# A change to a kernel

A Trainium2 kernel in raw Bass. Each change is traced through the code before it is run; then its result is given, and at the end why.

## The inputs

The reference program's inputs, by name, type and shape:

~~~text
x: float32 [32, 8, 256, 256]
L0_conv_W1: float32 [71, 32]
L0_conv_b1: float32 [32]
L0_conv_W2: float32 [32, 8]
L0_conv_b2: float32 [8]
L1_conv_fc0_w: float32 [4, 10, 4]
L1_conv_fc0_b: float32 [40]
L1_conv_w_w: float32 [4, 4, 10, 10]
L1_conv_w_b: float32 [4, 40]
L1_conv_sp_w1: float32 [4, 4, 10, 10, 12, 12, 2]
L1_conv_sp_w2: float32 [4, 4, 10, 10, 12, 12, 2]
L1_conv_betas: float32 [4, 4]
L1_conv_fc1_w: float32 [4, 128, 10]
L1_conv_fc1_b: float32 [512]
L1_conv_fc2_w: float32 [4, 2, 128]
L1_conv_fc2_b: float32 [8]
~~~

## The kernel

This version passes the check below. Parts that the changes do not touch are left out, as marked.

~~~python
from contextlib import ExitStack
import numpy as np
import concourse.bass as bass
from concourse import mybir
from concourse.alu_op_type import AluOpType as ALU
F32 = mybir.dt.float32
ACT = mybir.ActivationFunctionType
C, H, W = 8, 256, 256
HID = 32
G, SC, WID = 4, 2, 10
CH = G * WID
LAYERS = 4
KX, KY = 24, 12
MODES = 2 * KY
FF = 128
PIX = H * W
ROW2 = 2 * W
# ... lines 18 to 23 stand in the diff
XROWS = 264
PART = YY * W
SLOT = 4 * PART
PU = YY // 2
# ... lines 28 to 33 left out
def row_modes():
    return np.concatenate([np.arange(KX // 2), np.arange(-KX // 2, 0)])
def part_row(c, k, y):
    return CROWS * c + YY * k + y if k < NBLK and YY * k + y < CROWS else None
def row_table(rows):
    out = np.zeros((len(rows), 3, KX))
    for p, row in enumerate(rows):
        if row is not None:
            turn = 2 * np.pi / H * row * row_modes()
            out[p] = np.cos(turn), np.sin(turn), -np.sin(turn)
    return out
def fourier_tables():
    ky = np.arange(KY)
    row = 2 * np.pi / H * np.outer(np.arange(H), row_modes())
    col = 2 * np.pi / W * np.outer(np.arange(W), ky)
# ... lines 49 to 55 stand in the diff
    rows = block_rows().reshape(-1) % H
    inv_row = np.zeros((128, rows.size))
    weight = np.where(ky == 0, 1.0, 2.0)[:, None] / (H * W)
    inv_col = np.zeros((128, W))
    for r in range(4):
        inv_row[32 * r:32 * r + KX] = (np.cos, np.sin)[r % 2](row[rows]).T
        inv_col[32 * r:32 * r + KY] = weight * c.T
        inv_col[32 * r + KY:32 * r + 2 * KY] = -weight * s.T
# ... lines 64 to 67 left out
def grid_rows():
    gx, gy = grid_axes()
    rows = np.zeros((20, PART))
    for c in range(4):
        rows[4 * c:4 * c + 3] = np.repeat(gx[np.minimum(block_rows()[c], H - 1)], W, axis=1)
        rows[4 * c + 3] = np.tile(gy, YY)
    return rows.astype(np.float32)
def grid_modes():
    gx, gy = (a.astype(np.float64) for a in grid_axes())
    modes = np.zeros((G, 32, 3, 2, KY, 2))
    for n, image in enumerate((np.outer(gx, np.ones(W)), np.outer(np.ones(H), gy), np.ones((H, W)))):
        f = np.fft.rfft2(image)[:, :KY]
        f = np.concatenate([f[:KX // 2], f[-KX // 2:]])
        modes[:, :KX, n, 0] = np.stack([f.real, -f.imag], -1)
        modes[:, :KX, n, 1] = np.stack([f.imag, f.real], -1)
    return modes.reshape(128, 3, 4 * KY).astype(np.float32)
def turn_columns():
    pick = np.zeros((4, 32, 2, 4 + 3, 32), np.float32)
    for a in range(4):
        for n in [a, 4, 5 + a // 2]:
            pick[a, :KX, 0, n, :KX] = np.eye(KX)
            pick[a, :KX, 1, n, :KX] = -np.eye(KX)
    return pick.reshape(128, 2 * 7 * 32)
def group_mean():
    g = (np.arange(128) % C) // SC
    to = np.stack([g, np.arange(128) // 32, np.arange(128) % 32 // (NBLK * SC)])
    return np.where(g[:, None, None] == to[None], G / 128.0, 0.0).astype(np.float32)
# ... lines 95 to 107 left out
def program(nc, nb, x, conv1_w, conv1_b, conv2_w, conv2_b, lift_t, lift_b, lift_g, mix_w, mix_b, spec_w, betas,
            fc1_w, fc1_b, fc2_w, fc2_b, fwd_row, turn_id, fwd_col, inv_row, inv_col, grid, gridf, gmean, signs, out):
    with ExitStack() as ctx:
        def sb(name, shape, dt=F32):
            return ctx.enter_context(nc.sbuf_tensor(name, shape, dt))
        def sem(name):
            return ctx.enter_context(nc.semaphore(name))
        x1_d = nc.dram_tensor("x1_d", [C, XROWS, W], F32, kind="Internal")
        scr_d = nc.dram_tensor("scr_d", [2048], F32, kind="Internal")
# ... lines 117 to 122 stand in the diff
        arena = work[:, 8192:14336]
        acts = work[:, 14336:18432]
        xt = arena[:, 2048:6144]
        act = [acts[:, 2048 * n:2048 * n + 2048] for n in range(2)]
        aboves = shifted[:, 0:NQ * W]
        belows = shifted[:, NQ * W:2 * NQ * W]
# ... lines 129 to 138 stand in the diff
        ring = [work[:, 12800 + 480 * n:13280 + 480 * n] for n in range(4)]
        fx = work[:, FX_AT:FX_AT + 96].rearrange("p (c f) -> p c f", c=SC)
        fs = work[:, FS_AT:FS_AT + 48]
        prod = [work[:, 1536 + 480 * n:2016 + 480 * n] for n in range(2)]
        acc = work[:, 2560:3040]
        rot = work[:, 4096:6656].rearrange("p (n c m) -> p n c m", n=CH // 2, c=4)
        keep = sb("keep", [128, 960])
        accl = keep[:, 0:480]
        wl = keep[:, 480:960].rearrange("p (n f) -> p n f", n=SC)
        wspec = sb("wspec", [128, WID * WID * MODES])
        xo = [arena[:, 0:2048], wspec[:, 0:2048]]
        gst = sb("gst", [128, 4, 32, YY])
        c1w = sb("c1w", [128, 3, 2 * HID]); c1b = sb("c1b", [128, 1]); c2w = sb("c2w", [128, 32]); c2b = sb("c2b", [128, 1])
        compw = sb("compw", [128, G, 32])
        mix13 = sb("mix13", [128, 2, 32]); mix2 = sb("mix2", [128, G, 32])
        power = sb("power", [128, 3])
# ... lines 155 to 162 stand in the diff
        PS = ctx.enter_context(nc.psum_tensor("PS", [128, 8, 512], F32))
        gnps = [PS[:, 3, 0:6], PS[:, 7, 0:6]]
        mean, variances, rstds = mv[:, 2:3], mv[:, 6:9], mv[:, 9:12]
        rstd, spectral_rstd, row_rstd = mv[:, 9:10], mv[:, 10:11], mv[:, 11:12]
        spectral_shift, lift_mean, lift_rstd, lift_shift = mv[:, 12:13], mv[:, 13:14], mv[:, 14:15], mv[:, 15:16]
        s_w = sem("weights_loaded"); s_set = sem("setup_vector"); s_sact = sem("setup_scalar")
        s_set0 = sem("setup_products"); s_out0 = sem("setup_spread"); s_back = sem("setup_spread_loaded")
        s_x = sem("x_loaded"); s_stin = sem("stats_in"); s_stps = sem("stats_summed"); s_var = sem("variance")
        s_rstd = sem("rstd"); s_z = sem("z_ready")
        s_cop = sem("conv_operand_loaded"); s_bank = sem("banks_free"); s_lp = sem("lift_factors"); s_lnorm = sem("lift_normalised")
# ... lines 173 to 186 stand in the diff
        OUT = sum(OUTS)
        LOADED = 16 * NQ
        OPERANDS = 16 * (2 * NQ + 2)
        LIFTED = 16 * (4 + 4)
        X1_CH = XROWS * W
# ... lines 192 to 197 stand in the diff
        mixw0 = arena[0:NBLK * CH, 40:40 + NBLK * CH]
        gridm = arena[:, 1280:1424].rearrange("p (n f) -> p n f", n=3)
        term = arena[:, 1424:1904].rearrange("p (c f) -> p c f", c=WID)
# ... lines 201 to 203 left out
        spread = arena[:, 2176 + 264:2176 + 280].rearrange("p (n g) -> p n g", n=LAYERS)
# ... lines 205 to 207 left out
        consts = [(c1b[:, :], conv1_b), (c2w[:, :], conv2_w), (c2b[:, :], conv2_b),
                  (liftt[:, CH - 16:32], lift_t[:, CH - 16:32]),
                  *[(liftt[:, k:CH - 16:NBLK], lift_t[:, C * k:C * k + C]) for k in range(NBLK)], (liftb, lift_b), (lg, lift_g), (gridm, gridf), (mixb, mix_b),
                  (mixw0, mix_w[:, 0, :]), (beta[:, :], betas), (f1b, fc1_b), (raw2, fc2_w), (f2b[:, :], fc2_b),
                  (rtab[:, :, :, :], fwd_row), (sums[:, :, :, :], turn_id), (fcol[:, :, :], fwd_col), (invr[:, :], inv_row),
                  (invc[:, :], inv_col), (gm[:, :, :], gmean), (inside[:, :], signs), (flat[:, :], gridf[:, 2, :])]
# ... lines 214 to 217 left out
        setup_f = work[:, 0:480].rearrange("p (c f) -> p c f", c=WID)
        setup_prod = [work[:, 480 + 480 * n:960 + 480 * n] for n in range(2)]
        setup_acc = work[:, 1440:1920]
        def group_of(a, n):
            return (a + 4 * n) // WID
        def pixel_bank(lay, u):
            return 0 if u == PU - 1 and lay < LAYERS - 1 else 4 * ((u + 1) % 2)
        def inverse_banks(t, engine):
            first, count = 4 * (t % 2), 4 if t < 2 else 2
# ... lines 227 to 234 left out
        def unit(u):
            return hmem[:, :].rearrange("p (s z) -> p s z", s=4)[:, :, u * ROW2:u * ROW2 + ROW2]
        block = ctx.enter_context(nc.Block())
        def combed(dram, start, rows, channel=PIX):
            return bass.AP(dram, start, [[W, rows], [channel, C], [1, W]])
        @block.sync
        def _(sp_):
            for dst, src in consts:
                sp_.dma_start(dst, src, allow_slow_non_contiguous=True).then_inc(s_w, 16)
# ... lines 244 to 251 left out
            sp_.dma_start(bass.AP(scr_d, 0, [[1, NBLK * CH], [1, 1]]), mixb[:, 0:1]).then_inc(s_out0, 16)
            for n in range(LAYERS):
                sp_.dma_start(bass.AP(scr_d, 128 + 128 * n, [[1, 128], [1, 1]]), fscale[:, n:n + 1]).then_inc(s_out0, 16)
            for g in range(G):
                sp_.dma_start(bass.AP(scr_d, 640 + FF * g, [[1, FF], [1, 1]]), f1b[:, g:g + 1]).then_inc(s_out0, 16)
            sp_.wait_ge(s_out0, 16 * (1 + LAYERS + G))
            for g in range(G):
                sp_.dma_start(bias0[32 * g:32 * g + 1, :], bass.AP(scr_d, WID * g, [[WID, 1], [1, WID]])).then_inc(s_back, 16)
# ... lines 260 to 267 left out
            def load(i, n):
                kind, q = divmod(n, NQ)
                at, cols = i * (C * PIX), slice(q * W, q * W + W)
                if kind == 0:
                    sp_.dma_start(xt[:, cols], combed(x, at + NQ * q * W, NQ)).then_inc(s_x, 16)
                elif kind == 1 and q == 0:
                    sp_.dma_start(aboves[C:128, cols], combed(x, at, NQ - 1)).then_inc(s_cop, 16)
                elif kind == 1:
                    sp_.dma_start(aboves[:, cols], combed(x, at + (NQ * q - 1) * W, NQ)).then_inc(s_cop, 16)
                elif kind == 2 and q == NQ - 1:
                    sp_.dma_start(belows[0:128 - C, cols], combed(x, at + (NQ * q + 1) * W, NQ - 1)).then_inc(s_cop, 16)
                elif kind == 2:
                    sp_.dma_start(belows[:, cols], combed(x, at + (NQ * q + 1) * W, NQ)).then_inc(s_cop, 16)
# ... lines 281 to 285 left out
            def image(i, following):
                sp_.wait_ge(s_fo, i * PU + HEAD_FO)
# ... lines 288 to 291 left out
                def lift(c):
                    sp_.wait_ge(s_x1st[c], (i + 1) * (16 * sum(1 for t in range(NQ) if part_of(t) == c)))
                    sp_.dma_start(lifted[32 * c:32 * c + NBLK * C, :],
                                  bass.AP(x1_d, CROWS * c * W, [[X1_CH, C], [YY * W, NBLK], [1, PART]])).then_inc(s_lift, 16)
                for u in range(UNITS):
                    sp_.wait_ge(s_x1, i * UNITS + (u + 1 + HEAD_X1))
# ... lines 298 to 303 left out
                sp_.wait_ge(s_out, i * OUT + HEAD_OUT)
                for l in range(1, LAYERS):
# ... lines 306 to 315 left out
                def rows_of(dram, start, channel, c, k, a, n):
                    return bass.AP(dram, start + (CROWS * c + YY * k + 2 * a) * W, [[channel, C], [1, n * W]])
                def residual(q):
                    a, b = PIECES[q]
                    for c in range(4):
                        for k in range(NBLK):
                            p, n = 32 * c + C * k, kept(k, a, b)
                            if n > 0:
                                sp_.dma_start(xo[q % 2][p:p + C, 0:n * W], rows_of(x1_d, 0, X1_CH, c, k, a, n)).then_inc(s_xr[q % 2], 16)
                def store(q):
                    a, b = PIECES[q]
                    sp_.wait_ge(s_fo, i * PU + (b + HEAD_FO))
                    for c in range(4):
                        for k in range(NBLK):
                            p, n = 32 * c + C * k, kept(k, a, b)
                            if n > 0:
# ... lines 332 to 337 stand in the diff
                    for n in range(PACE * u, min(PACE * u + PACE, PARTS)):
                        sp_.wait_ge(s_silu, i * (2 * FFP) + (24 * u + 4 * (n - PACE * u) + 1))
                        load(following, n)
                    if u + 1 == PIECES[0][1]:
                        store(0)
                        sp_.wait_ge(s_out, i * OUT + (OUTS[0] + HEAD_OUT))
                        residual(2)
                    elif u + 1 == PIECES[1][1]:
# ... lines 346 to 351 stand in the diff
            sp_.dma_start(bass.AP(x1_d, PIX, [[X1_CH, C], [1, X1_CH - PIX]]), lifted[0:C, 0:X1_CH - PIX]).then_inc(s_pad, 16)
            for n in range(PARTS):
                load(0, n)
            sp_.wait_ge(s_bo, 16 * G)
            for t in range(4):
                for l in range(LAYERS):
                    for g in range(G):
                        sp_.dma_start(biasn[32 * t:32 * t + 1, l, 5 * g:5 * g + 5, t % 2],
# ... lines 360 to 365 stand in the diff
            image(nb - 1, nb - 1)
            sp_.wait_ge(s_out, nb * OUT + HEAD_OUT)
        @block.tensor
        def _(pe):
            pe.wait_ge(s_w, LOADS)
            pe.wait_ge(s_set, 1)
            for c in range(4):
                nc.tensor.matmul(PS[32 * c:32 * c + 32, 0, 0:NBLK * CH], liftt, mixw0, start=True, stop=True,
                                 tile_position=(0, 32 * c))
            nc.tensor.matmul(PS[0:NBLK * CH, 1, 0:1], mixw0, liftb, start=True, stop=True).then_inc(s_set0, 1)
            pe.wait_ge(s_set, SETUP_V)
            pe.sem_inc(s_mm2, HEAD_MM2)
            def group_sum(n, r, at):
                pe.wait_ge(s_stin, at + (r + 1))
                for layout in range(3):
                    mm = nc.tensor.matmul(gnps[n][:, 2 * layout + r:2 * layout + r + 1], gm[:, layout, :], mv[:, 3 * r:3 * r + 1],
                                          start=True, stop=True)
                mm.then_inc(s_stps, 1)
# ... lines 384 to 390 stand in the diff
                    for t, rows in enumerate((above, below)):
                        for r in range(4):
                            to = PS[64 * t:64 * t + 64, bank + r, :].rearrange("p (y x) -> p y x", x=W)
                            mm = nc.tensor.matmul(to[:, :, lo:hi], c1w[32 * r:32 * r + 32, dx, :],
                                                  rows[32 * r:32 * r + 32, 2 * u:2 * u + 2, lo + dx - 1:hi + dx - 1],
                                                  start=dx == 1, stop=dx == 2, tile_position=(32 * r, 64 * t))
                    return mm
                def conv2(u):
                    pe.wait_ge(s_relu, i * UNITS + u + 1)
                    pe.wait_ge(s_relv, i * UNITS + u + 1)
                    for r in range(4):
                        mm = nc.tensor.matmul(PS[32 * r:32 * r + 32, 4 * (u % 2), :], c2w[:, :],
                                              hid[u % 2][:, r * 512:r * 512 + 512], start=True, stop=True,
                                              tile_position=(0, 32 * r))
                    mm.then_inc(s_mm2, 1)
# ... lines 406 to 411 stand in the diff
                    if u:
                        conv2(u - 1)
                    conv1(u, 2).then_inc(s_mm1, 1)
                conv2(UNITS - 1)
                pe.wait_ge(s_t0, i * UNITS + UNITS)
                pe.sem_inc(s_bank, 1)
                for b in range(8):
                    for j in range(2):
                        for r in range(4):
                            mm = nc.tensor.matmul(PS[32 * j:32 * j + 24, r, 0:256], fcol[32 * r:32 * r + 32, b, :],
                                                  turnx[32 * r:32 * r + 32, 8 * j:8 * j + 8, b, :],
# ... lines 423 to 429 stand in the diff
                    for t, (src, dst) in enumerate(((slice(0, 24), slice(0, 24)), (slice(12, 24), slice(0, 12)),
# ... lines 431 to 437 stand in the diff
                mm.then_inc(s_f, 1)
                group_sum(1, 1, i * 4 + 2)
                def summed(bank, g, pick, terms, first, last):
                    to = PS[:, bank, 120 * g:120 * g + 120].rearrange("p (o r k) -> p r o k", o=5, r=2)
                    by = terms.rearrange("p (r o k s) -> p r o k s", r=2, o=WID, s=2)
                    for s in range(2):
                        begin, end = first and s == 0, last and s == 1
                        for t in range(2):
                            nc.tensor.matmul(to[64 * t:64 * t + 32], sums[:, 0, pick, :], by[:, :, t:WID:2, :, s], start=begin,
                                             stop=end, tile_position=(0, 64 * t), skip_group_check=True)
                            for r in range(2):
                                mm = nc.tensor.matmul(to[64 * t + 32:64 * t + 64, 1 - r], sums[:, r, pick, :],
# ... lines 450 to 455 stand in the diff
                    pe.sem_inc(s_bank, 1)
                    for t in range(3):
                        bank, count = 4 * (t % 2), 4 if t < 2 else 2
                        if t == 2:
                            pe.wait_ge(s_gA, n + 1)
                            pe.wait_ge(s_gD, n + 1)
                            pe.sem_inc(s_bank, 1)
                        for g in range(G):
                            for a in range(count):
                                p, ch = 64 * (a % 2), 5 * g + 2 * t + a // 2
                                if lay % 2:
                                    mm = nc.tensor.matmul(PS[32 * g:32 * g + MODES, bank + a, 0:4 * NBLK * YY],
                                                          rot[p:p + 32 + KX, ch, 0, 0:MODES], invr[p:p + 32 + KX, :], start=True,
                                                          stop=True, tile_position=(p, 32 * g))
                                else:
                                    mm = nc.tensor.matmul(PS[:, bank + a, NBLK * YY * g:NBLK * YY * g + NBLK * YY],
                                                          rot[p:p + 32 + KX, ch, :, :].rearrange("p c m -> p (c m)"),
# ... lines 473 to 515 stand in the diff
                        pe.wait_ge(s_pr, done + (n + 1))
                        for g in sorted({group_of(0, n), group_of(3, n)}):
                            strips = [a for a in range(4) if group_of(a, n) == g]
                            pick = 4 if len(strips) == 4 else 5 + strips[0] // 2
                            first = n == 0 or group_of(0, n - 1) < g and group_of(3, n - 1) < g
                            last = n == WID - 1 or group_of(0, n + 1) > g
                            mm = summed(1, g, pick, ring[n % 4], first, last)
                        mm.then_inc(s_sum, 1)
                def pixels(lay):
                    for u in range(PU):
                        at = pixel_bank(lay, u)
                        if u >= 2:
                            before = u if at != pixel_bank(lay, u - 2) else u - 1
                            pe.wait_ge(s_hrow, i * (4 * PU) + (lay * PU + before))
                            if lay == LAYERS - 1:
                                pe.wait_ge(s_hlast, i * PU + before)
# ... lines 532 to 536 left out
                        pe.sem_inc(s_bank, 1)
                        for s in range(4):
                            for r in range(4):
                                if lay == 0:
                                    w, src = compw[32 * r:32 * r + 28, s, :], lifted[32 * r:32 * r + 28, u * ROW2:u * ROW2 + ROW2]
                                else:
                                    src = hmem[32 * r:32 * r + 30, s * PART + u * ROW2:s * PART + u * ROW2 + ROW2]
# ... lines 544 to 546 left out
                                nc.tensor.matmul(PS[32 * s:32 * s + 32, at + r, :], w, src, start=True, stop=True,
                                                 tile_position=(32 * r, 32 * s))
                        if u == 0:
                            pe.wait_ge(s_gA, (i * 4 + lay) * 3 + 3)
                            pe.wait_ge(s_gD, (i * 4 + lay) * 3 + 3)
                            pe.sem_inc(s_bank, 1)
                        for y in range(2):
                            for r in range(4):
                                mm = nc.tensor.matmul(PS[:, at + r, y * W:y * W + W],
                                                      gst[32 * r:32 * r + MODES, :, :, 2 * u + y].rearrange("p s o -> p (s o)"),
                                                      invc[32 * r:32 * r + MODES, :], start=False, stop=True,
# ... lines 558 to 568 stand in the diff
                mm.then_inc(s_sum, 1)
# ... lines 570 to 575 stand in the diff
                    u, kg = divmod(p, BLOCKS)
                    k, g = divmod(kg, G)
                    for r in range(4):
                        mm = nc.tensor.matmul(PS[:, fc_bank(p, r), :], f1w[32 * r:32 * r + 31, k, g, :],
                                              hmem[32 * r:32 * r + 31, g * PART + u * ROW2:g * PART + u * ROW2 + ROW2],
                                              start=True, stop=True, tile_position=(32 * r, 0))
                        if r in (0, 3):
                            mm.then_inc(s_fc1, 1)
                def fc2(p):
# ... lines 585 to 588 left out
                    if kg == 0:
                        pe.wait_ge(s_fo, i * PU + (u + HEAD_FO))
                    for c in range(4):
                        mm = nc.tensor.matmul(PS[32 * c:32 * c + 32, 7, :], f2w[:, k, g, :],
                                              act[p % 2][:, c * ROW2:c * ROW2 + ROW2],
                                              start=kg == 0, stop=final, tile_position=(0, 32 * c))
                    if final:
# ... lines 596 to 601 stand in the diff
                        pe.wait_ge(s_silu, i * (2 * FFP) + (2 * p + 1))
                        if p == (PU - 2) * BLOCKS + 2:
                            group_sum(0, 0, i * 4 + 4)
                            pe.wait_ge(s_stin, i * 4 + 6)
                        if p == (PU - 2) * BLOCKS + 5:
# ... lines 607 to 611 left out
        def _(act_):
            act_.wait_ge(s_set, 1)
            for k in range(NBLK):
                for g in range(G):
                    p = CH * k + WID * g
                    for l in range(1, LAYERS):
# ... lines 618 to 625 left out
                    for c in range(4):
                        q = 32 * c + k
                        act_.dma_start(f1w[q:q + 28:NBLK, k, g, :], fc1_w[WID * g:WID * g + WID, FF * g:FF * g + FF]).then_inc(s_w, 16)
# ... lines 629 to 637 left out
            def inverse_kept(i, lay):
                for t in range(3):
                    act_.wait_ge(s_g, (i * 4 + lay) * 3 + (t + 1))
                    dst, src = inverse_part(t, 0)
                    nc.scalar.activation(dst, src, ACT.Identity).then_inc(s_gA, 1)
            def image(i):
                for u in range(UNITS):
                    act_.wait_ge(s_mm1, i * UNITS + u + 1)
                    act_.wait_ge(s_mm2, i * UNITS + u + (HEAD_MM2 - 1))
                    bank = 4 * (u % 2)
                    nc.scalar.activation(hid[u % 2][:, 0:1024], PS[:, bank:bank + 2, :].rearrange("p a b -> p (a b)"), ACT.Relu,
# ... lines 649 to 653 left out
                                         scale=lift_rstd).then_inc(s_lnorm, 1)
                for lay in range(LAYERS):
                    inverse_kept(i, lay)
# ... lines 657 to 663 stand in the diff
                for s in range(2 * FFP):
                    p, rest = divmod(s, 2)
                    act_.wait_ge(s_fc1, i * (2 * FFP) + (s + 1))
                    strips, bank = (slice(ROW2, 4 * ROW2), fc_bank(p, 1)) if rest else (slice(0, ROW2), 3)
                    nc.scalar.activation(act[p % 2][:, strips], PS[:, bank:bank + (3 if rest else 1), :].rearrange("p a b -> p (a b)"),
                                         ACT.Silu).then_inc(s_silu, 1)
# ... lines 670 to 672 left out
        def _(dve):
            V = nc.vector
            def products(dst, w, f):
                return V.tensor_tensor(dst.rearrange("p (r o f) -> p r o f", r=2, o=WID),
# ... lines 677 to 685 left out
            dve.sem_inc(s_x1, HEAD_X1)
            dve.sem_inc(s_out, HEAD_OUT)
            dve.sem_inc(s_fo, HEAD_FO)
# ... lines 689 to 694 left out
            V.memset(c1w[:, :, :], 0.0)
            V.memset(raw13, 0.0)
            V.memset(rawp, 0.0)
# ... lines 698 to 705 stand in the diff
            V.drain()
            for r in range(4):
                V.memset(gst[32 * r:32 * r + 1, :, 30:31, :], float(PIX))
# ... lines 709 to 731 left out
            V.tensor_tensor(mixb[:, 0:1], PS[0:NBLK * CH, 1, 0:1], mixb[:, 0:1], ALU.add)
# ... lines 733 to 742 left out
            for n in range(3):
                dst = term if n else setup_f
# ... lines 745 to 763 left out
            dve.wait_ge(s_back, 16 * (G + LAYERS * G + BLOCKS))
# ... lines 765 to 797 left out
            def operands(image, at, nth):
                V.bn_aggr(mv[:, 0:2], stats[:, :, :].rearrange("p a b -> p (a b)"))
                V.drain().then_inc(s_stin, 1)
                dve.wait_ge(s_stps, at + 1)
                centred(0, at)
                dve.wait_ge(s_stps, at + 2)
# ... lines 804 to 821 left out
            def relu(i, u):
                bank = 4 * (u % 2) + 2
                dve.wait_ge(s_mm1, i * UNITS + u + 1)
                V.tensor_scalar(hid[u % 2][:, 1024:2048], PS[:, bank:bank + 2, :].rearrange("p a b -> p (a b)"), c1b[:, 0:1], 0.0,
                                ALU.add, ALU.max).then_inc(s_relv, 1)
            def conv_result(i, u):
                dve.wait_ge(s_mm2, i * UNITS + u + (HEAD_MM2 + 1))
# ... lines 829 to 835 left out
            def first_modes(i):
                at, nth = i * 4 + 2, i * 2 + 1
# ... lines 838 to 840 left out
                V.transpose(rows_x[0:64, :], bass.AP(PS, 0, [[4096, 64], [1, C], [512, 4], [8, 32]])).then_inc(s_ft, 1)
                dve.wait_ge(s_stps, at + 1)
                centred(1, at)
                dve.wait_ge(s_stps, at + 2)
# ... lines 845 to 850 left out
                dve.wait_ge(s_f, i * 4 + 1)
# ... lines 852 to 871 left out
            def mixed(lay, bank):
                V.tensor_copy(rot[:, :, 0, 0:MODES], PS[:, bank, 0:CH // 2 * MODES].rearrange("p (n m) -> p n m", n=CH // 2))
                V.drain()
                V.tensor_tensor(rot[:, :, 0, 0:MODES:KY], rot[:, :, 0, 0:MODES:KY], biasn[:, lay, :, :], ALU.add)
                V.drain()
                if lay % 2 == 0:
                    V.tensor_scalar(rot[:, :, 1, 0:MODES], rot[:, :, 0, 0:MODES], inside[:, 3:4], None, ALU.mult)
                    V.drain()
                    V.scalar_tensor_tensor(rot[:, :, 1, 0:KY], rot[:, :, 0, KY:MODES], inside[:, 5:6], rot[:, :, 1, 0:KY],
                                           ALU.mult, ALU.add)
                    V.scalar_tensor_tensor(rot[:, :, 1, KY:MODES], rot[:, :, 0, 0:KY], inside[:, 4:5], rot[:, :, 1, KY:MODES],
# ... lines 883 to 886 left out
                dve.sem_inc(s_ot, 1)
            def inverse_kept(i, lay):
                for t in range(3):
                    dve.wait_ge(s_g, (i * 4 + lay) * 3 + (t + 1))
                    dst, src = inverse_part(t, 1)
                    V.tensor_copy(dst, src).then_inc(s_gD, 1)
            def turn(i, lay, u):
# ... lines 894 to 908 stand in the diff
                fo = lambda first, dims: bass.AP(work, F_AT + first, [[WORK, 128], [48, WID], *dims])
                by = lambda sign, dims: bass.AP(fsc, 30 * sign + 10 * (l - 1), [[60, 128], [1, WID], *dims])
                dve.wait_ge(s_f, i * 4 + l + 1)
                V.tensor_tensor(fo(0, [[25, 2], [2, KY]]), zs(0, [[0, 2], [1, KY]]), by(0, [[0, 2], [0, KY]]), ALU.mult)
                V.tensor_tensor(fo(24, [[2, KY]]), zs(KY, [[1, KY]]), by(0, [[0, KY]]), ALU.mult)
                V.tensor_tensor(fo(1, [[2, KY]]), zs(KY, [[1, KY]]), by(1, [[0, KY]]), ALU.mult)
# ... lines 915 to 924 left out
            dve.wait_ge(s_bi, 16 * 4 * LAYERS * G)
            with dve.Fori(0, nb) as i:
                relu(i, 0)
                for u in range(UNITS):
                    conv_result(i, u)
                V.drain()
                first_modes(i)
                dve.wait_ge(s_sum, i * PR + 1)
# ... lines 933 to 946 stand in the diff
                for u in range(PU):
                    dve.wait_ge(s_row, i * (4 * PU) + (3 * PU + u + 1))
                    at = pixel_bank(LAYERS - 1, u)
                    V.tensor_copy(unit(u)[:, 2:4], PS[:, at + 2:at + 4, :]).then_inc(s_hlast, 1)
                for q, (a, b) in enumerate(PIECES):
                    dve.wait_ge(s_xr[q % 2], i * sum(OUTS[q % 2::2]) + sum(OUTS[q % 2:q + 1:2]))
                    for u in range(a, b):
                        dve.wait_ge(s_fc2, i * PU + (u + 1))
                        rows = xo[q % 2][:, (u - a) * ROW2:(u - a) * ROW2 + ROW2]
                        V.scalar_tensor_tensor(rows, PS[:, 7, :], f2b[:, 0:1], rows, ALU.add, ALU.add).then_inc(s_fo, 1)
                        if u == 5:
                            x_stats(i + 1)
                        if u == PU - 3:
                            operands(i + 1, i * 4 + 4, i * 2 + 2)
        @block.gpsimd
        def _(pool):
# ... lines 963 to 969 left out
def layouts(x, L0_conv_W1, L0_conv_b1, L0_conv_W2, L0_conv_b2, L1_conv_fc0_w, L1_conv_fc0_b, L1_conv_w_w, L1_conv_w_b,
# ... lines 971 to 1000 left out
    betas[:NBLK * CH, 0:4] = np.tile(np.repeat(be, WID, axis=1), (1, NBLK)).T
# ... lines 1002 to 1036 left out
~~~

## The check

Each version is built for the chip and then run in the instruction-level simulator with its race detector on. The run must end, and the outputs must be finite and agree with the reference within bounds. A version can fail by a data race, a semaphore race, a deadlock, NaN or inf, wrong values, a read of memory that it has not written, or a refusal by the build. The simulator fills memory that was never written with NaN and refuses most reads of bytes that still belong to an earlier tile.

## Change 1, to the kernel above

~~~diff
--- before.py
+++ after.py
@@ -18,6 +18,8 @@
 NQ = 16
 UNITS = 8
 CHUNKS = 8
+FCW1 = 3 * G * FF
+FCW = FCW1 + 3 * G * 32
 NBLK = 3
 CROWS = 64
 YY = 22
@@ -49,7 +51,8 @@
     c, s = np.cos(col), np.sin(col)
     cell = [(p // 32, p % 32) for p in range(128)]
     steps = [row_table([part_row(2 * n + q // 16, q // 4 % 4, 4 * j + q % 4) for j, q in cell]) for n in range(2)]
-    steps.append(row_table([part_row(q // 8, q // 2 % 4, 16 + 2 * j + q % 2) if j < 3 else None for j, q in cell]))
+    steps.append(row_table([part_row(q // 8, q // 2 % 4, 16 + 2 * (j // 2) + q % 2) for j, q in cell]))
+    steps.append(row_table([part_row(q // 8, q // 2 % 4, 20 + q % 2) for j, q in cell]))
     steps += [row_table([128 * j + 16 * (q // 4) + 4 * r + q % 4 if j < 2 else None for j, q in cell]) for r in range(4)]
     fwd_row = np.stack(steps, 1).reshape(128, -1)
     fwd_col = np.tile(np.concatenate([c, -s], 1).reshape(8, 32, 2 * KY).transpose(1, 0, 2), (4, 1, 1))
@@ -117,6 +120,7 @@
         hmem = sb("hmem", [128, SLOT])
         hid = [hmem[:, 4096 + 2048 * n:6144 + 2048 * n] for n in range(2)]
         lifted = hmem[:, 3 * PART:4 * PART]
+        fcw_d = nc.dram_tensor("fcw_d", [128, FCW], F32, kind="Internal")
         WORK = 18432
         work = sb("work", [128, WORK])
         shifted = work[:, 0:8192]
@@ -129,10 +133,10 @@
         above = aboves.rearrange("p (q x) -> p q x", x=W)
         below = belows.rearrange("p (q x) -> p q x", x=W)
         pairs = [work[:, 4096 * j:4096 * j + 4096].rearrange("p (s x y k) -> p s y x k", s=4, x=8, y=4) for j in range(4)]
-        singles = [work[:, at:at + 2048].rearrange("p (s x y k) -> p s y x k", s=4, x=8, y=2) for at in (16384, 0, 2048)]
         turnx = acts.rearrange("p (q x k) -> p q x k", q=NQ, x=8)
         rows_a = work[:, 8192:10752]
         rows_b = work[:, 10752:12032]
+        rows_c = work[:, 4096:5376]
         rows_x = work[:, 0:1024]
         F_AT, FX_AT, FS_AT = 12288, 1024, 1120
         fsb = work[:, F_AT:F_AT + 480].rearrange("p (c f) -> p c f", c=WID)
@@ -155,8 +159,12 @@
         beta = sb("beta", [128, 12]); sp = sb("sp", [128, 12]); spt = sb("spt", [128, 12]); rsp = sb("rsp", [128, 12])
         fscale = sb("fscale", [128, LAYERS]); bias = sb("bias", [128, WID, LAYERS])
         biasn = sb("biasn", [128, LAYERS, CH // 2, 2]); fsc = sb("fsc", [128, 2, 3, WID])
-        f1w = sb("f1w", [128, NBLK, G, FF]); f2w = sb("f2w", [128, NBLK, G, 32]); f2b = sb("f2b", [128, 1])
-        rtab = sb("rtab", [128, 7, 3, KX]); sums = sb("sums", [128, 2, 7, 32]); fcol = sb("fcol", [128, 8, 2 * KY])
+        fcw = sb("fcw", [128, 2048]); f2b = sb("f2b", [128, 1])
+        f1w = fcw[:, 0:FCW1].rearrange("p (k g f) -> p k g f", k=NBLK, g=G)
+        singles = [part.rearrange("p (s x y k) -> p s y x k", s=4, x=8, y=2)
+                   for part in (work[:, 16384:18432], fcw[:, 0:2048], work[:, 2048:4096])]
+        f2w = fcw[:, FCW1:FCW].rearrange("p (k g m) -> p k g m", k=NBLK, g=G)
+        rtab = sb("rtab", [128, 8, 3, KX]); sums = sb("sums", [128, 2, 7, 32]); fcol = sb("fcol", [128, 8, 2 * KY])
         invr = sb("invr", [128, NBLK * 4 * YY]); invc = sb("invc", [128, W])
         gm = sb("gm", [128, 3, 128]); inside = sb("inside", [128, 7]); flat = sb("flat", [128, 4 * KY])
         stats = sb("stats", [128, CHUNKS, 6]); mv = sb("mv", [128, 16])
@@ -173,14 +181,14 @@
         s_mm1 = sem("conv1_done"); s_relu = sem("relu_done_scalar"); s_relv = sem("relu_done_vector"); s_mm2 = sem("conv2_done"); s_x1 = sem("x1_chunk")
         s_x1st = [sem(f"x1_part{n}_stored") for n in range(4)]
         s_lift = sem("lift_loaded")
-        s_row = sem("unit_summed"); s_hrow = sem("unit_ready_scalar"); s_hlast = sem("unit_ready_vector")
+        s_row = sem("unit_summed"); s_hrow = sem("unit_ready_scalar"); s_hlast = sem("unit_ready_vector"); s_half = sem("half_unit_ready_scalar")
         s_wsp = sem("spectral_weights")
         s_t0 = sem("x1_turned"); s_tr = sem("unit_turned"); s_x0 = sem("x1_columns"); s_col = sem("columns_transformed")
         s_ft = sem("rows_turned"); s_f = sem("modes_summed"); s_pr = sem("products"); s_sum = sem("products_summed")
         s_ot = sem("modes_mixed"); s_g = sem("inverse_rows"); s_gA = sem("inverse_rows_kept_scalar")
         s_gD = sem("inverse_rows_kept_vector"); s_bo = sem("bias_spread"); s_bi = sem("bias_spread_loaded")
         s_fc1 = sem("fc1_done"); s_silu = sem("silu_done"); s_fc2 = sem("fc2_done")
-        s_pad = sem("rows_below_cleared"); s_xr = [sem(f"residual{n}_loaded") for n in range(2)]; s_fo = sem("result_ready"); s_out = sem("result_stored")
+        s_pad = sem("rows_below_cleared"); s_fcs = sem("fc_weights_saved"); s_fcw = sem("fc_weights_loaded"); s_xr = [sem(f"residual{n}_loaded") for n in range(2)]; s_fo = sem("result_ready"); s_out = sem("result_stored")
         HEAD_MM2, HEAD_X1, HEAD_OUT, HEAD_FO = 2, 2, 1, 2
         FFP = PU * BLOCKS - G
         OUTS = [16 * sum(1 for c in range(4) for k in range(NBLK) if kept(k, a, b) > 0) for a, b in PIECES]
@@ -192,6 +200,8 @@
         TR = (LAYERS - 1) * PU
         PR = 1 + (LAYERS - 1) * WID
         WSP = 16 * 16
+        COL = (LAYERS - 1) * 3
+        FT = 1 + COL
         liftt = arena[0:NBLK * CH, 0:32]
         liftb = arena[0:NBLK * CH, 32:33]
         mixb = arena[0:NBLK * CH, 36:40]
@@ -332,6 +342,7 @@
                                 sp_.dma_start(rows_of(out, i * (C * PIX), PIX, c, k, a, n), xo[q % 2][p:p + C, 0:n * W]
                                               ).then_inc(s_out, 16)
                 sp_.wait_ge(s_ot, i * 4 + 4)
+                sp_.dma_start(fcw[:, 0:FCW], fcw_d[:, :]).then_inc(s_fcw, 16)
                 residual(0)
                 residual(1)
                 for u in range(PU):
@@ -346,6 +357,7 @@
                         store(1)
                 store(2)
             sp_.wait_ge(s_set, SETUP_V)
+            sp_.dma_start(fcw_d[:, :], fcw[:, 0:FCW]).then_inc(s_fcs, 16)
             for g in range(G):
                 sp_.dma_start(bass.AP(scr_d, 1152 + 40 * g, [[40, 1], [1, 40]]),
                               bias[32 * g:32 * g + 1, :, :].rearrange("p o l -> p (o l)")).then_inc(s_bo, 16)
@@ -360,6 +372,7 @@
                                       bass.AP(scr_d, 1152 + 40 * g + LAYERS * (t // 2) + l, [[1, 1], [2 * LAYERS, 5]]),
                                       allow_slow_non_contiguous=True).then_inc(s_bi, 16)
             sp_.wait_ge(s_pad, 16)
+            sp_.wait_ge(s_fcs, 16)
             if nb > 1:
                 with sp_.Fori(0, nb - 1) as i:
                     image(i, i + 1)
@@ -384,7 +397,6 @@
             for r in range(2):
                 group_sum(0, r, 0)
             with pe.Fori(0, nb) as i:
-                pe.wait_ge(s_fo, i * PU + HEAD_FO)
                 def conv1(u, dx):
                     bank = 4 * (u % 2)
                     lo, hi = max(0, 1 - dx), min(W, W + 1 - dx)
@@ -406,6 +418,8 @@
                 for u in range(UNITS):
                     pe.wait_ge(s_z, i * UNITS + u + 1)
                     pe.wait_ge(s_x1, i * UNITS + u + (HEAD_X1 - 1))
+                    if u == 1:
+                        pe.wait_ge(s_fo, i * PU + HEAD_FO)
                     pe.sem_inc(s_bank, 1)
                     conv1(u, 1)
                     conv1(u, 0)
@@ -423,7 +437,7 @@
                                                   start=b == 0, stop=b == 7, tile_position=(32 * r, 32 * j))
                 mm.then_inc(s_x0, 1)
                 group_sum(1, 0, i * 4 + 2)
-                pe.wait_ge(s_ft, i * 7 + 1)
+                pe.wait_ge(s_ft, i * FT + 1)
                 pe.sem_inc(s_bank, 1)
                 turned_x = rows_x.rearrange("p (c r f) -> p c r f", c=C, r=4)
                 for r in range(4):
@@ -431,7 +445,7 @@
                                                     (slice(0, 12), slice(12, 24)))):
                         for g in range(G):
                             to = PS[32 * g:32 * g + KX, 5, 0:48].rearrange("p (c f) -> p c f", c=SC)
-                            mm = nc.tensor.matmul(to[:, :, dst], rtab[0:64, 3 + r, t, :],
+                            mm = nc.tensor.matmul(to[:, :, dst], rtab[0:64, 4 + r, t, :],
                                                   turned_x[0:64, 2 * g:2 * g + 2, r, src],
                                                   start=(r, t) == (0, 0), stop=(r, t) == (3, 2), tile_position=(0, 32 * g),
                                                   skip_group_check=True)
@@ -450,6 +464,10 @@
                                                       by[:, r, t:WID:2, :, s], start=begin and r == 0, stop=end and r == 1,
                                                       tile_position=(0, 64 * t + 32), skip_group_check=True)
                     return mm
+                def spin(bank, count):
+                    for _ in range(count):
+                        nc.tensor.matmul(PS[:, bank, 0:504], gm[:, 0, :], rtab.rearrange("p a b c -> p (a b c)")[:, 0:504], start=True,
+                                         stop=True)
                 def inverse_rows(lay):
                     n = (i * 4 + lay) * 3
                     pe.wait_ge(s_ot, i * 4 + lay + 1)
@@ -473,43 +491,57 @@
                                                           invr[p:p + 32 + KX, 0:NBLK * YY], start=True, stop=True,
                                                           tile_position=(p, 0), skip_group_check=True)
                         mm.then_inc(s_g, 1)
-                def columns(lay, last):
-                    n = i * 6 + 2 * lay
-                    pe.wait_ge(s_tr, i * TR + lay * PU + (PU if last else UNITS))
-                    if last:
-                        pe.wait_ge(s_ft, i * 7 + 2 * lay + 2)
-                    else:
-                        pe.wait_ge(s_hrow, i * (4 * PU) + (lay * PU + 9))
+                def column(part, b, j, r, bank, at, yy, first, last):
+                    to = PS[32 * j:32 * j + 24, bank + r, at:at + 128 * yy].rearrange("p (s k y) -> p s y k", s=4, y=yy)
+                    return nc.tensor.matmul(to, fcol[32 * r:32 * r + 32, b, :], part[32 * r:32 * r + 32, :, :, b, :], start=first,
+                                            stop=last, tile_position=(32 * r, 32 * j))
+                def columns_a(lay):
+                    pe.wait_ge(s_tr, i * TR + lay * PU + UNITS)
+                    pe.wait_ge(s_hrow, i * (4 * PU) + (lay * PU + 9))
                     pe.sem_inc(s_bank, 1)
-                    many, yy = (3, 2) if last else (4, 4)
                     for b in range(8):
-                        for j in range(many):
+                        for j in range(4):
                             for r in range(4):
-                                part = singles[j] if last else pairs[j]
-                                to = PS[32 * j:32 * j + 24, 4 + r, 0:128 * yy].rearrange("p (s k y) -> p s y k", s=4, y=yy)
-                                mm = nc.tensor.matmul(to, fcol[32 * r:32 * r + 32, b, :],
-                                                      part[32 * r:32 * r + 32, :, :, b, :], start=b == 0, stop=b == 7,
-                                                      tile_position=(32 * r, 32 * j))
+                                mm = column(pairs[j], b, j, r, 4, 0, 4, b == 0, b == 7)
                     mm.then_inc(s_col, 1)
-                def rows(lay, last):
-                    pe.wait_ge(s_ft, i * 7 + 2 * lay + (3 if last else 2))
-                    if not last:
-                        pe.wait_ge(s_hrow, i * (4 * PU) + (lay * PU + PU))
+                def columns_b(lay):
+                    pe.wait_ge(s_tr, i * TR + lay * PU + UNITS + 2)
+                    pe.wait_ge(s_ft, i * FT + 3 * lay + 2)
                     pe.sem_inc(s_bank, 1)
-                    high = 96 if last else 128
-                    for step in ((2,) if last else (0, 1)):
+                    for b in range(4):
+                        for j in range(4):
+                            for r in range(4):
+                                mm = column(singles[j // 2], 4 * (j % 2) + b, j, r, 4, 0, 2, b == 0, b == 3)
+                    mm.then_inc(s_col, 1)
+                def columns_c(lay):
+                    pe.wait_ge(s_tr, i * TR + lay * PU + PU)
+                    pe.sem_inc(s_bank, 1)
+                    for b in range(2):
+                        for j in range(4):
+                            for r in range(4):
+                                mm = column(singles[2], 2 * j + b, j, r, 0, 256, 2, b == 0, b == 1)
+                    mm.then_inc(s_col, 1)
+                def rows(lay, part, halves, step):
+                    turned = part.rearrange("p (c h f) -> p c h f", c=CH, h=halves)
+                    for h in range(halves):
                         for t, (src, dst) in enumerate(((slice(0, 24), slice(0, 24)), (slice(12, 24), slice(0, 12)),
                                                         (slice(0, 12), slice(12, 24)))):
                             for a in range(4):
                                 to = PS[32 * a:32 * a + KX, 0, 0:240].rearrange("p (n f) -> p n f", n=WID)
-                                if last:
-                                    by = rows_b.rearrange("p (c f) -> p c f", c=CH)[0:96, a:CH:4, src]
-                                else:
-                                    by = rows_a.rearrange("p (c h f) -> p c h f", c=CH, h=2)[:, a:CH:4, step, src]
-                                mm = nc.tensor.matmul(to[:, :, dst], rtab[0:high, step, t, :], by, start=(step, t) == (0, 0),
-                                                      stop=(step, t) == (2, 2), tile_position=(0, 32 * a), skip_group_check=True)
-                    if last:
-                        mm.then_inc(s_f, 1)
+                                mm = nc.tensor.matmul(to[:, :, dst], rtab[:, step + h, t, :], turned[:, a:CH:4, h, src],
+                                                      start=(step + h, t) == (0, 0), stop=(step + h, t) == (3, 2),
+                                                      tile_position=(0, 32 * a), skip_group_check=True)
+                    return mm
+                def transform(lay):
+                    columns_b(lay)
+                    columns_c(lay)
+                    rows(lay, rows_a, 2, 0)
+                    pe.wait_ge(s_ft, i * FT + 3 * lay + 3)
+                    pe.sem_inc(s_bank, 1)
+                    rows(lay, rows_b, 1, 2)
+                    pe.wait_ge(s_ft, i * FT + 3 * lay + 4)
+                    pe.sem_inc(s_bank, 1)
+                    rows(lay, rows_c, 1, 3).then_inc(s_f, 1)
                 def mode_sums(l):
                     done = i * PR + (1 + (l - 1) * WID)
                     for n in range(WID):
@@ -558,11 +590,10 @@
                                                       tile_position=(32 * r, 0), skip_group_check=True)
                         mm.then_inc(s_row, 1)
                         if u == 9 and lay < LAYERS - 1:
-                            columns(lay, False)
+                            columns_a(lay)
                     if lay < LAYERS - 1:
-                        rows(lay, False)
-                        columns(lay, True)
-                        rows(lay, True)
+                        transform(lay)
+                spin(2, 3)
                 pe.wait_ge(s_pr, i * PR + 1)
                 for g in range(G):
                     mm = summed(6, g, g, acc, True, True)
@@ -570,6 +601,7 @@
                 for lay in range(LAYERS):
                     if lay:
                         mode_sums(lay)
+                    spin(2, 3 if lay % 2 == 0 else 1)
                     inverse_rows(lay)
                     pixels(lay)
                 def fc1(p):
@@ -596,6 +628,7 @@
                         mm.then_inc(s_fc2, 1)
                 pe.wait_ge(s_hrow, (i + 1) * (4 * PU))
                 pe.wait_ge(s_hlast, (i + 1) * PU)
+                pe.wait_ge(s_fcw, (i + 1) * 16)
                 fc1(0)
                 for p in range(FFP):
                     if p + 1 < FFP:
@@ -657,7 +690,10 @@
                     for u in range(PU):
                         act_.wait_ge(s_row, i * (4 * PU) + (lay * PU + u + 1))
                         at = pixel_bank(lay, u)
-                        if lay < LAYERS - 1:
+                        if lay < LAYERS - 1 and u == PU - 1:
+                            nc.scalar.activation(unit(u)[:, 0:2], PS[:, at:at + 2, :], ACT.Silu).then_inc(s_half, 1)
+                            nc.scalar.activation(unit(u)[:, 2:4], PS[:, at + 2:at + 4, :], ACT.Silu).then_inc(s_hrow, 1)
+                        elif lay < LAYERS - 1:
                             nc.scalar.activation(unit(u), PS[:, at:at + 4, :], ACT.Silu).then_inc(s_hrow, 1)
                         else:
                             nc.scalar.activation(unit(u)[:, 0:2], PS[:, at:at + 2, :], ACT.Identity).then_inc(s_hrow, 1)
@@ -698,8 +734,7 @@
             V.memset(mix13[:, :, :], 0.0)
             V.memset(mix2[:, :, :], 0.0)
             V.memset(lifted, 0.0)
-            V.memset(f1w[:, :, :, :], 0.0)
-            V.memset(f2w[:, :, :, :], 0.0)
+            V.memset(fcw[:, :], 0.0)
             V.memset(compw[:, :, :], 0.0)
             V.memset(bias[:, :, :], 0.0)
             V.memset(bias0, 0.0)
@@ -894,15 +929,20 @@
                 dve.wait_ge(s_hrow, i * (4 * PU) + (lay * PU + u + 1))
                 to = pairs[u // 2][:, :, 2 * (u % 2):2 * (u % 2) + 2] if u < UNITS else singles[u - UNITS]
                 V.transpose(to, unit(u)).then_inc(s_tr, 1)
-            def turned_rows(lay, last):
-                yy, high, part = (2, 96, rows_b) if last else (4, 128, rows_a)
-                size = 320 if last else 640
+            def turn_last(i, lay):
+                dve.wait_ge(s_half, i * (LAYERS - 1) + (lay + 1))
+                V.transpose(singles[2][:, 0:2], unit(PU - 1)[:, 0:2])
+                dve.wait_ge(s_hrow, i * (4 * PU) + (lay * PU + PU))
+                V.transpose(singles[2][:, 2:4], unit(PU - 1)[:, 2:4])
+                V.drain().then_inc(s_tr, 1)
+            def turned_rows(lay, part, bank, at, yy):
+                size = 160 * yy
                 for g in range(G):
                     if lay % 2:
-                        src = bass.AP(PS, 4 * 512 + 32 * yy * g, [[4096, high], [3 * yy, WID], [512, 4], [1, 4 * yy]])
+                        src = bass.AP(PS, bank * 512 + at + 32 * yy * g, [[4096, 128], [3 * yy, WID], [512, 4], [1, 4 * yy]])
                     else:
-                        src = bass.AP(PS, (4 + g) * 512, [[4096, high], [3 * yy, WID], [32 * yy, 4], [1, 4 * yy]])
-                    V.transpose(part[0:high, size * g:size * g + size], src)
+                        src = bass.AP(PS, (bank + g) * 512 + at, [[4096, 128], [3 * yy, WID], [32 * yy, 4], [1, 4 * yy]])
+                    V.transpose(part[:, size * g:size * g + size], src)
                 V.drain().then_inc(s_ft, 1)
             def next_modes(i, l):
                 zs = lambda first, dims: bass.AP(PS, first, [[4096, 128], [24, WID], *dims])
@@ -933,14 +973,15 @@
                 mixed(0, 6)
                 inverse_kept(i, 0)
                 for lay in range(LAYERS - 1):
-                    for u in range(UNITS + 1):
+                    for u in range(UNITS + 2):
                         turn(i, lay, u)
-                    dve.wait_ge(s_col, i * 6 + (2 * lay + 1))
-                    turn(i, lay, 9)
-                    turned_rows(lay, False)
-                    turn(i, lay, 10)
-                    dve.wait_ge(s_col, i * 6 + (2 * lay + 2))
-                    turned_rows(lay, True)
+                    dve.wait_ge(s_col, i * COL + (3 * lay + 1))
+                    turned_rows(lay, rows_a, 4, 0, 4)
+                    turn_last(i, lay)
+                    dve.wait_ge(s_col, i * COL + (3 * lay + 2))
+                    turned_rows(lay, rows_b, 4, 0, 2)
+                    dve.wait_ge(s_col, i * COL + (3 * lay + 3))
+                    turned_rows(lay, rows_c, 0, 256, 2)
                     next_modes(i, lay + 1)
                     mixed(lay + 1, 1)
                     inverse_kept(i, lay + 1)
~~~

### Trace

1. Hunks in order.
   - FCW1 = 1536 and FCW = 1920 are new.
   - Row tables: the last step splits in two, making 8 steps.
   - `fcw_d` is a new DRAM tensor. `singles` is rebuilt, and `rows_c` = `work[:, 4096:5376]` is new.
   - `f1w` and `f2w` become views of `fcw`. `singles[1]` is `fcw[:, 0:2048]`. `rtab` grows to 8 steps.
   - Semaphores `s_half`, `s_fcs` and `s_fcw` are new. COL = 9, FT = 10.
   - Sync saves `fcw` once and reloads it per image.
   - PE: the `s_fo` wait moves to u == 1; first-mode tables use `4 + r`; `spin` is new; columns/rows become `columns_a/b/c`, `rows`, `transform`; an `s_fcw` wait precedes `fc1(0)`.
   - ACT: unit 10 splits in two for layers 0 to 2.
   - DVE: one memset for `fcw`, `turn_last`, a new `turned_rows`, a new layer loop.

2. Space. The largest tensors are `hmem` 90112 B, `work` 73728, `gst` 11264, `wspec` 9600, `fcw` 8192, `keep` 3840, `rtab` 2304, `sums` 1792, `fcol` 1536, `gm` 1536, `invr` 1056 and `invc` 1024: 205984 B. The small ones are `c1w` 768, `c2w` 128, `compw` 512, `mix13` 256, `mix2` 512, `biasn` 640, `fsc` 240, `bias` 160, the four 12-wide tensors 192, `flat` 192, `stats` 192, `mv` 64 and about 68 of scraps: 3924. The total is 209908 B. The Trainium skill's SBUF page leaves about 208 KiB, so about 2,900 B remain, enough for modest padding.

3. Tables. Steps number 2 + 1 + 1 + 4 = 8, so first modes at `4 + r` are right. For `columns_b`, j = 0, 1 use `singles[0]` (unit 8, rows 16 and 17) with x 0..3 and 4..7; j = 2, 3 use `singles[1]` (rows 18 and 19). The table `16 + 2 * (j // 2) + q % 2` agrees. For `columns_c`, x = 2j + b covers 0..7 of unit 10, and `20 + q % 2` for every j agrees. The contraction over 128 partitions adds the partial sums.

4. Is `fcw` lost? Sync saves it after `sp_.wait_ge(s_set, SETUP_V)` and waits `s_fcs` 16 before any `image`. The first overwrite is DVE `turn` at u = 9. It follows `s_hrow`, hence pixels on `lifted`, whose loads are issued inside `image`; the wait guarding pixels on `s_lift` is in left-out lines. The reload waits `s_ot` i*4+4. DVE gives that after the `s_f` of layer 2, which follows every `columns_b` read. `fc1(0)` waits `s_fcw` (i+1)*16. In the next image, DVE has met all of `s_fc2` before it overwrites. No gap shows here.

5. Work overlays. `singles[2]` is the upper half of `pairs[0]`; `turn_last` runs after `s_col` 3lay+1, so `columns_a` has finished. `rows_c` lies in `pairs[1]`, `rows_a` and `rows_b` in `pairs[2]`, all written after the same count. `rot` overwrites `rows_c` only after `s_f`, which the last `rows_c` matmul raises. These are ordered.

6. Counts. `s_tr` per layer: units 0..9 give ten and `turn_last` one, so 11 = PU, times 3 = TR. `s_ft` per image: 1 + 9 = FT. `s_col`: 3 × 3 = COL. `s_half`: 3 per image, waited as i*3 + lay + 1. `s_hrow` still rises once for unit 10. For lay 0, `columns_b` needs `s_ft` 2, given by `rows_a`, which needs only `s_col` 1. `columns_c` needs `s_tr` 11 from `turn_last`, which needs no later PE work. There is no cycle.

7. The moved `s_fo` wait. `conv1(0, ...)` writes banks 0 to 3. The last `fc2` result DVE may still read is bank 7. Unit 1 uses banks 4 to 7 and meets the wait first. The guard on the last ACT reads of the fc1 banks is in left-out lines 585-588. Nothing printed makes this a fault.

8. `spin(2, 3)` writes bank 2, 504 columns out of the 576 in `rtab`. Its first use in an image follows the `s_ft` wait of the last `rows_c` read, so bank 2 is free. Later uses follow `s_f`-ordered work and `summed`, which writes bank 1 or 6. No reader of bank 2 remains.

9. `columns_c` writes banks 0..3, columns 256..511. ACT has emptied unit 10: `s_tr` +11 follows the DVE wait on `s_hrow` +11. Partitions 24..31 of each quadrant keep finite pixel data from unit 10, and they land in f = 24..31, which `src` never picks. DVE meanwhile reads banks 4..7 for `rows_b`. That much is separate.

10. What touches bank 0 next? DVE runs `dve.wait_ge(s_col, i * COL + (3 * lay + 3))` and then `turned_rows(lay, rows_c, 0, 256, 2)`. For even lay the first transpose (g = 0) reads `(0 + 0) * 512 + 256` onwards, bank 0 on all 128 partitions. For odd lay every g reads `[512, 4]`, so bank 0 each time. PE, after `columns_c`, runs `rows(lay, rows_a, 2, 0)` and `rows(lay, rows_b, 1, 2)`, both writing `PS[32 * a:32 * a + KX, 0, 0:240]`: bank 0, every quadrant.

11. Does any wait separate them? Lay 0, image 0: DVE drains `rows_b` and raises `s_ft` to 3. PE, waiting at `s_ft` 3lay+3 = 3, starts the `rows_b` matmuls into bank 0. PE raised `s_col` to 3 with the last `columns_c` matmul, before `rows_a`, so DVE's wait on 3 is already met and DVE begins the bank 0 transpose. PE's next wait, `s_ft` 4, stands after the `rows_b` matmuls; DVE's next wait, `s_f`, after all the transposes. `pe.sem_inc(s_bank, 1)` delays neither engine. So the release of `rows_b` by DVE starts both accesses together, and `rows_a` is unordered with the DVE read too.

12. Do disjoint columns save it? The byte ranges 0..239 and 256..511 differ. The Trainium skill's PSUM page says a TensorE write and a VectorE read in one bank and 32-partition quadrant raise a collision even at disjoint columns, and that guarding must be by bank and quadrant, not by address. All four quadrants coincide here. In the code before, `rows` wrote bank 0 while `turned_rows` read banks 4 to 7, so this meeting is new. The `start` of `rows_a` also clears the written bits of bank 0 over columns 256..511; the data stays, so that alone is not wrong values.

13. Weighing. Capacity, the `fcw` reload, the overlays and the semaphore counts hold. The fault met first is the pair in bank 0: `rows` on PE against `turned_rows` of `rows_c` on DVE, in layer 0 of the first image. No semaphore orders it, and it repeats every layer before the last. The forecast is a PSUM bank conflict; the remaining doubt is whether disjoint bytes in one bank count as a conflict in the simulator.

Verdict before the run: it fails with a data race (chance of passing: 27 in 100).

### Result

The version failed with a data race.

~~~text
PsumBankConflict: PSUM bank conflict (core 0): DVE READ(PS) and the earlier PE WRITE(PS) both use PSUM bank 0, partitions 0-31, and nothing orders them: the earlier instruction is PE instruction #944 and engine DVE is only synchronized with PE instructions through #935.
Prior Instruction I-2465 :  PE Matmult out=[dt.float32@PS_set+12:[[4096, 24], [24, 10], [1, 12]]] in=[dt.float32@work_set+8192:[[18432, 128], [256, 10], [1, 12]], dt.float32@rtab_set+48:[[576, 128], [1, 24]]] start_tensor_calc=False stop_tensor_calc=False tile_size=(128, 32) tile_position=(0, 0) 
Current Instruction I-8534 : DVE StreamTranspose wait:S[columns_transformed]>=R[DVE_tmp_8531] out=[dt.float32@work_set+4096:[[18432, 128], [1, 320]]] in=[dt.float32@PS_set+256:[[4096, 128], [6, 10], [64, 4], [1, 8]]] 
~~~

## Trying a fix

Steps 10 and 11 found it. I-2465 is `rows` reading `rows_a` at work+8192 into bank 0; I-8534 reads PS+256 for `rows_c`. The third `s_col` count must follow the `rows_b` matmuls instead of `columns_c`, keeping bank 0 quiet without another semaphore.

~~~diff
--- before.py
+++ after.py
@@ -520,6 +520,5 @@
                         for j in range(4):
                             for r in range(4):
-                                mm = column(singles[2], 2 * j + b, j, r, 0, 256, 2, b == 0, b == 1)
-                    mm.then_inc(s_col, 1)
+                                column(singles[2], 2 * j + b, j, r, 0, 256, 2, b == 0, b == 1)
                 def rows(lay, part, halves, step):
                     turned = part.rearrange("p (c h f) -> p c h f", c=CH, h=halves)
@@ -539,5 +538,5 @@
                     pe.wait_ge(s_ft, i * FT + 3 * lay + 3)
                     pe.sem_inc(s_bank, 1)
-                    rows(lay, rows_b, 1, 2)
+                    rows(lay, rows_b, 1, 2).then_inc(s_col, 1)
                     pe.wait_ge(s_ft, i * FT + 3 * lay + 4)
                     pe.sem_inc(s_bank, 1)
~~~

DVE now reads banks 0 to 3 only after PE finishes both earlier row steps, and PE writes bank 0 again only after `s_ft` 3lay+4. `s_col` still rises three times per layer. No cycle arises: `rows_b` needs `s_ft` 3lay+3, which rests on `s_col` 3lay+2. While `rows_a` writes bank 0, DVE reads banks 4 to 7. A second hidden fault in the weight reload or the moved `s_fo` wait remains the main risk. Chance of passing: 82 in 100.

The patched version passed the check.

The run confirms that the patch cures the fault in the simulator; it was not run on a chip. Holding the third `s_col` count until after the `rows_b` matmuls gives up the overlap of the `rows_c` transposes with `rows_a` and `rows_b`, which was the fault. `rows_a` may still run beside the turning of `rows_b`, bank 0 against banks 4 to 7.

## Why change 1 failed

The Trainium skill's PSUM page settles the chip: a TensorE write and a VectorE read in one bank and quadrant collide even at disjoint columns, and the read mostly returns wrong data. A chip is harmed whenever the two overlap (not run).

Before the change, `rows` also wrote bank 0, but `turned_rows` read banks 4 to 7, so the lines were kept apart by bank.

The trace in hindsight. The forecast was right; steps 10 to 12 decided it. Step 11 leads with the `rows_b` matmuls and adds that "`rows_a` is unordered with the DVE read too"; the message names the `rows_a` pair.

Step 2 is false: "`fcol` 1536". It is 8 × 24 × 4 = 768 B, so the listed tensors total 209140 B and leave about 3,700 B of about 208 KiB.

Step 8 is false: the first spin "follows the `s_ft` wait of the last `rows_c` read". It follows `pe.wait_ge(s_ft, i * FT + 1)`, the turn of `rows_x`; that still frees bank 2.

Step 12 miscalls 0..239 and 256..511 "byte ranges": they are fp32 columns of four bytes each. Its conclusion stands.

Steps 4 and 7 partly rest on left-out lines; the patched version passed with the weight reload and the moved `s_fo` wait as the change wrote them. The failing run settles step 13's doubt: disjoint columns count as a conflict.

To carry over. When a change makes two engines among TensorE, VectorE and ScalarE use one PSUM bank, check that something orders every pair of their accesses in the same 32-partition quadrant of it, even where the columns differ.
